# A change to a kernel

A Trainium2 kernel in Tile. Each change is traced through the code before it is run; then its result is given, and at the end why.

## The inputs

From the reference program:

~~~python
kernel_name = 'mk_conv_preact_d2_conv_nchw48_bc757a'
def setup_inputs(seed: int = 0):
    np.random.seed(seed)
    _w = jnp.asarray
    def _rec_inputs():
        import jax
        import jax.numpy as jnp
        _gk = jax.random.key(seed)
        x = -0.0004039 + 1 * jax.random.normal(jax.random.fold_in(_gk, 1), (32, 48, 64, 128), jnp.float32)
        return x
    x = _rec_inputs()
    def _L0_conv_setup():
        import jax, jax.numpy as jnp
        import numpy as np
        B, C, H, W = (32, 48, 64, 128)
        K = 5
        def _conv1d(x, w, b):
            y = jax.lax.conv_general_dilated(x, w, window_strides=(1,), padding=[(2, 2)], dimension_numbers=('NCH', 'OIH', 'NCH'))
            return y + b[None, :, None]
        key = jax.random.key(seed)
        ks = jax.random.split(key, 7)
        s = 0.02
        return {'x': jax.random.normal(ks[0], (B, C, H, W), dtype=jnp.float32), 'down_w': jax.random.normal(ks[1], (C, C, K), dtype=jnp.float32) * s, 'down_b': jax.random.normal(ks[2], (C,), dtype=jnp.float32) * s, 'right_w': jax.random.normal(ks[3], (C, C, K), dtype=jnp.float32) * s, 'right_b': jax.random.normal(ks[4], (C,), dtype=jnp.float32) * s, 'left_w': jax.random.normal(ks[5], (C, C, K), dtype=jnp.float32) * s, 'left_b': jax.random.normal(ks[6], (C,), dtype=jnp.float32) * s}
    _L0_conv_all = _L0_conv_setup()
    _L0_conv_in = {k: v for k, v in _L0_conv_all.items() if k in ('down_w', 'down_b', 'right_w', 'right_b', 'left_w', 'left_b', )}
    del _L0_conv_all
    def _L1_conv_setup():
        import jax, jax.numpy as jnp
        import numpy as np
        B, C, H, W = (32, 48, 64, 128)
        K = 5
        def _conv1d(x, w, b):
            y = jax.lax.conv_general_dilated(x, w, window_strides=(1,), padding=[(2, 2)], dimension_numbers=('NCH', 'OIH', 'NCH'))
            return y + b[None, :, None]
        key = jax.random.key(seed)
        ks = jax.random.split(key, 7)
        s = 0.02
        return {'x': jax.random.normal(ks[0], (B, C, H, W), dtype=jnp.float32), 'down_w': jax.random.normal(ks[1], (C, C, K), dtype=jnp.float32) * s, 'down_b': jax.random.normal(ks[2], (C,), dtype=jnp.float32) * s, 'right_w': jax.random.normal(ks[3], (C, C, K), dtype=jnp.float32) * s, 'right_b': jax.random.normal(ks[4], (C,), dtype=jnp.float32) * s, 'left_w': jax.random.normal(ks[5], (C, C, K), dtype=jnp.float32) * s, 'left_b': jax.random.normal(ks[6], (C,), dtype=jnp.float32) * s}
    _L1_conv_all = _L1_conv_setup()
    _L1_conv_in = {k: v for k, v in _L1_conv_all.items() if k in ('down_w', 'down_b', 'right_w', 'right_b', 'left_w', 'left_b', )}
    del _L1_conv_all
    return {
        "x": x,
        "L0_conv_down_w": _L0_conv_in["down_w"],
        "L0_conv_down_b": _L0_conv_in["down_b"],
        "L0_conv_right_w": _L0_conv_in["right_w"],
        "L0_conv_right_b": _L0_conv_in["right_b"],
        "L0_conv_left_w": _L0_conv_in["left_w"],
        "L0_conv_left_b": _L0_conv_in["left_b"],
        "L1_conv_down_w": _L1_conv_in["down_w"],
        "L1_conv_down_b": _L1_conv_in["down_b"],
        "L1_conv_right_w": _L1_conv_in["right_w"],
        "L1_conv_right_b": _L1_conv_in["right_b"],
        "L1_conv_left_w": _L1_conv_in["left_w"],
        "L1_conv_left_b": _L1_conv_in["left_b"],
    }
~~~

## The kernel

This version passes the check below.

~~~python
from contextlib import ExitStack
import concourse.bass as bass
import concourse.tile as tile
from concourse import mybir
from concourse._compat import with_exitstack
F32 = mybir.dt.float32
AF = mybir.ActivationFunctionType
ALU = mybir.AluOpType
C = 48
ODD = 64
P = ODD + C
TAPS = 5
GROUPS = 16
GN_EPS = 1e-5
G = 4
LANES = 2
NX = 2
DOWN, RIGHT, LEFT = range(3)
SIDES = (slice(0, C), slice(ODD, ODD + C))
@with_exitstack
def kernel_body(
    ctx: ExitStack,
    tc: tile.TileContext,
    x: bass.AP,
    w: bass.AP,
    bias: bass.AP,
    mask: bass.AP,
    out: bass.AP,
):
    nc = tc.nc
    B, _, H, W = x.shape
    HP, WP = H // 2, W // 2
    NCHAINS = B // G
    SEG = 512
    NSEG = HP * W // SEG
    cpool = ctx.enter_context(tc.tile_pool(name="cpool", bufs=1))
    carry_pool = ctx.enter_context(tc.tile_pool(name="carry", bufs=2))
    stat_pool = ctx.enter_context(tc.tile_pool(name="stat", bufs=2))
    dram = ctx.enter_context(tc.tile_pool(name="dram", bufs=1, space=bass.MemoryType.DRAM))
    ps_scan = ctx.enter_context(
        tc.tile_pool(name="ps_scan", bufs=3, space=bass.MemoryType.PSUM)
    )
    ps_stat = ctx.enter_context(
        tc.tile_pool(name="ps_stat", bufs=1, space=bass.MemoryType.PSUM)
    )
    w_sb = cpool.tile([P, 2, 3, 3, P], F32, tag="w_sb", name="w_sb")
    b_sb = cpool.tile([P, 2, 3], F32, tag="b_sb", name="b_sb")
    mask_sb = cpool.tile([P, P], F32, tag="mask_sb", name="mask_sb")
    xts = [
        [cpool.tile([P, HP, W], F32, tag=f"x{i}_{k}", name=f"x{i}_{k}") for k in range(NX)]
        for i in range(LANES)
    ]
    maps = [
        cpool.tile([P, G, WP, 2, HP], F32, tag=f"map{i}", name=f"map{i}")
        for i in range(LANES)
    ]
    lasts = [
        cpool.tile([P, G, WP], F32, tag=f"last{i}", name=f"last{i}") for i in range(LANES)
    ]
    mid = dram.tile([B, C, H, W], F32, tag="mid", name="mid")
    for i, t in enumerate(maps + [xt for lane in xts for xt in lane]):
        eng = nc.vector if i % 2 else nc.gpsimd
        eng.memset(t[32:64], 0.0)
    nc.scalar.dma_start(mask_sb, mask)
    nc.scalar.dma_start(b_sb, bias)
    nc.scalar.dma_start(w_sb, w)
    def rows(ap: bass.AP, b: int, side: int) -> bass.AP:
        return ap[b].rearrange("c (q r) w -> r c q w", r=2)[side]
    def load_x(lane: int, src: bass.AP, b: int) -> bass.AP:
        xt = xts[lane][b % G % NX]
        for side in range(2):
            nc.sync.dma_start(xt[SIDES[side]], rows(src, b, side))
        return xt
    def store_x(dst: bass.AP, b: int, xt: bass.AP):
        for side in range(2):
            nc.sync.dma_start(rows(dst, b, side), xt[SIDES[side]])
    def add_scan(lane: int, j: int, xt: bass.AP):
        nc.gpsimd.tensor_tensor(
            xt, xt, maps[lane][:, j].rearrange("c p r q -> c q (p r)"), ALU.add
        )
    def stats(xt: bass.AP, key: str):
        def small(n, name):
            return stat_pool.tile([P, n], F32, tag=name, name=f"{name}_{key}")
        st = stat_pool.tile([P, NSEG, 6], F32, tag="st", name=f"st_{key}")
        flat = xt.rearrange("c q w -> c (q w)")
        for s in range(NSEG):
            nc.vector.bn_stats(st[:, s, :], flat[:, bass.ts(s, SEG)])
        mv = small(2, "mv")
        nc.vector.bn_aggr(mv, st.rearrange("c s k -> c (s k)"))
        ps = ps_stat.tile([P, 2], F32, tag="ps_stat", name=f"ps_stat_{key}")
        nc.tensor.matmul(ps[:, 0:1], mask_sb, mv[:, 0:1], start=True, stop=True)
        mean = small(1, "mean")
        nc.vector.tensor_copy(mean, ps[:, 0:1])
        dev = small(1, "dev")
        nc.vector.tensor_sub(dev, mv[:, 0:1], mean)
        sq = small(1, "sq")
        nc.vector.scalar_tensor_tensor(sq, dev, dev, mv[:, 1:2], ALU.mult, ALU.add)
        nc.tensor.matmul(ps[:, 1:2], mask_sb, sq, start=True, stop=True)
        var = small(1, "var")
        nc.vector.tensor_scalar(var, ps[:, 1:2], GN_EPS, None, ALU.add)
        std = small(1, "std")
        nc.scalar.activation(std, var, AF.Sqrt)
        r0 = small(1, "r0")
        nc.vector.reciprocal(r0, std)
        t0 = small(1, "t0")
        nc.vector.scalar_tensor_tensor(t0, var, r0, r0, ALU.mult, ALU.mult)
        t1 = small(1, "t1")
        nc.vector.tensor_scalar(t1, t0, -0.5, 1.5, ALU.mult, ALU.add)
        scale = small(1, "scale")
        nc.vector.tensor_mul(scale, r0, t1)
        offset = small(1, "offset")
        nc.vector.scalar_tensor_tensor(offset, mean, -1.0, scale, ALU.mult, ALU.mult)
        return scale, offset
    def normalize(lane: int, j: int, xt: bass.AP, scale: bass.AP, offset: bass.AP):
        view = xt.rearrange("c q (p r) -> c p r q", r=2)
        for hs in range(2):
            hsl = SIDES[hs]
            nc.scalar.activation(
                maps[lane][SIDES[0], j, :, hs, :],
                view[hsl, :, 0, :],
                AF.Identity,
                bias=offset[hsl],
                scale=scale[hsl],
            )
            nc.gpsimd.tensor_scalar(
                maps[lane][SIDES[1], j, :, hs, :],
                view[hsl, :, 1, :],
                scale[hsl],
                offset[hsl],
                ALU.mult,
                ALU.add,
            )
    def step(lane: int, layer: int, way: int, key: str, prev, inp, dst):
        n = prev.shape[2]
        ps = ps_scan.tile([P, G, n], F32, tag=f"ps{lane}", name=f"ps_{key}")
        wt = w_sb[:, layer, way]
        nc.tensor.matmul(ps, wt[:, 1], prev, start=True, stop=False)
        nc.tensor.matmul(
            ps[:, :, 1:n], wt[:, 0], prev[:, :, 0 : n - 1], start=False, stop=False
        )
        nc.tensor.matmul(
            ps[:, :, 0 : n - 1], wt[:, 2], prev[:, :, 1:n], start=False, stop=True
        )
        nc.vector.scalar_tensor_tensor(
            dst, ps, b_sb[:, layer, way : way + 1], inp, ALU.add, ALU.add
        )
    def place(lane: int, h: int, carry: bass.AP):
        q, hs = divmod(h, 2)
        for ws in range(2):
            nc.scalar.copy(maps[lane][SIDES[hs], :, :, ws, q], carry[SIDES[ws]])
    def scan(lane: int, layer: int, key: str, early):
        m, last = maps[lane], lasts[lane]
        def row(h):
            return m[:, :, :, h % 2, h // 2]
        def col(v):
            return m[:, :, v // 2, v % 2, :]
        for h in range(1, H):
            dst = row(h) if h < H - 1 else last
            step(lane, layer, DOWN, f"{key}d{h}", row(h - 1), row(h), dst)
            yield
        place(lane, H - 1, last)
        prev = last
        for h in range(H - 2, -1, -1):
            carry = carry_pool.tile(
                [P, G, WP], F32, tag=f"carry{lane}", name=f"carry_{key}u{h}"
            )
            inp = row(h - 1) if h else last
            step(lane, layer, DOWN, f"{key}u{h}", prev, inp, carry)
            place(lane, h, carry)
            prev = carry
            yield
        for v in range(1, W):
            step(lane, layer, RIGHT, f"{key}r{v}", col(v - 1), col(v), col(v))
            yield
        for v in range(W - 2, -1, -1):
            if v == 24:
                early()
            step(lane, layer, LEFT, f"{key}l{v}", col(v + 1), col(v), col(v))
            yield
    def run_lane(lane: int):
        chains = list(range(lane, NCHAINS, LANES))
        for j in range(G):
            b = chains[0] * G + j
            xt = load_x(lane, x, b)
            normalize(lane, j, xt, *stats(xt, f"x{b}"))
            yield
        for ci, chain in enumerate(chains):
            b0 = chain * G
            for layer, (src, dst) in enumerate(((x, mid), (mid, out))):
                tiles = []
                def fetch():
                    tiles.append(load_x(lane, src, b0 + len(tiles)))
                def early():
                    for _ in range(NX):
                        fetch()
                yield from scan(lane, layer, f"{chain}L{layer}", early)
                for j in range(G):
                    xt, b = tiles[j], b0 + j
                    add_scan(lane, j, xt)
                    store_x(dst, b, xt)
                    yield
                    if layer == 0:
                        normalize(lane, j, xt, *stats(xt, f"m{b}"))
                    elif ci + 1 < len(chains):
                        nb = chains[ci + 1] * G + j
                        xt = load_x(lane, x, nb)
                        normalize(lane, j, xt, *stats(xt, f"x{nb}"))
                    if len(tiles) < G:
                        fetch()
                    yield
    lanes = [run_lane(i) for i in range(LANES)]
    while lanes:
        lanes = [lane for lane in lanes if next(lane, "end") != "end"]
_WAYS = ("down", "right", "left")
def _weights(np, inputs):
    w = np.zeros((P, 2, 3, 3, P), np.float32)
    b = np.zeros((P, 2, 3), np.float32)
    for layer in range(2):
        for way, name in enumerate(_WAYS):
            taps = np.asarray(inputs[f"L{layer}_conv_{name}_w"]).transpose(2, 1, 0)
            bias = np.asarray(inputs[f"L{layer}_conv_{name}_b"])
            for so in range(2):
                b[SIDES[so], layer, way] = bias
                for si in range(2):
                    for d in range(3):
                        k = 2 * (d - 1) + si - so + TAPS // 2
                        if 0 <= k < TAPS:
                            w[SIDES[si], layer, way, d, SIDES[so]] = taps[k]
    return w, b
def _group_mask(np):
    group = np.full(P, -1)
    for s in SIDES:
        group[s] = np.arange(C) // (C // GROUPS)
    same = (group[:, None] == group[None, :]) & (group[:, None] >= 0)
    return np.where(same, np.float32(GROUPS / (2 * C)), np.float32(0))
def kernel(**inputs):
    import numpy as np
    import concourse.bacc as bacc
    from concourse.bass_utils import run_bass_kernel_spmd
    x = np.ascontiguousarray(inputs["x"])
    w, b = _weights(np, inputs)
    arrays = {"in_x": x, "in_w": w, "in_b": b, "in_mask": _group_mask(np)}
    nc = bacc.Bacc("TRN2", target_bir_lowering=False, num_devices=1)
    args = [
        nc.dram_tensor(name, a.shape, mybir.dt.from_np(a.dtype), kind="ExternalInput").ap()
        for name, a in arrays.items()
    ]
    args.append(nc.dram_tensor("out_0", x.shape, F32, kind="ExternalOutput").ap())
    with tile.TileContext(nc) as tc:
        kernel_body(tc, *args)
    r = run_bass_kernel_spmd(nc, [arrays], core_ids=[0])
    return r.results[0]["out_0"]
~~~

## The check

Each version is built for the chip and then run in the instruction-level simulator with its race detector on. The run must end, and the outputs must be finite and agree with the reference within bounds. A version can fail by a data race, a semaphore race, a deadlock, NaN or inf, wrong values, a read of memory that it has not written, or a refusal by the build. The simulator fills memory that was never written with NaN and refuses most reads of bytes that still belong to an earlier tile. Tile gives a tile its slot at its first write; tiles of one tag take their slots in the order in which the code first writes them, while other ready work may be reordered; a deadlock over slots is found when the kernel is built.

## Change 1, to the kernel above

~~~diff
--- before.py
+++ after.py
@@ -12,11 +12,39 @@
 TAPS = 5
 GROUPS = 16
 GN_EPS = 1e-5
-G = 4
-LANES = 2
-NX = 2
+SIDES = (slice(0, C), slice(ODD, ODD + C))
+GB = 8
+HB = GB // 2
+E8 = 8
+FULL = 128
+NG = E8 * C // FULL
+SHIFT = 20
+CH = 2
+RB = 8
 DOWN, RIGHT, LEFT = range(3)
-SIDES = (slice(0, C), slice(ODD, ODD + C))
+LOADS = tuple(slice(a, b) for a, b in ((0, 4), (4, 12), (12, 20))) + tuple(
+    slice(a, min(a + 8, 64)) for a in range(20, 64, 8)
+)
+EARLY = 3
+PRODUCTS = (
+    (0, 0, 0),
+    (0, 1, 0),
+    (1, 0, 0),
+    (1, 1, 0),
+    (2, 0, -1),
+    (2, 1, 0),
+    (1, 2, 0),
+    (0, 2, 1),
+    (2, 2, 0),
+)
+def pieces():
+    for e in range(E8):
+        lo = C * e
+        while lo < C * (e + 1):
+            hi = min(C * (e + 1), (lo // FULL + 1) * FULL)
+            yield e, lo - C * e, hi - C * e, lo // FULL, lo % FULL
+            lo = hi
+PIECES = tuple(pieces())
 @with_exitstack
 def kernel_body(
     ctx: ExitStack,
@@ -29,188 +57,305 @@
 ):
     nc = tc.nc
     B, _, H, W = x.shape
-    HP, WP = H // 2, W // 2
-    NCHAINS = B // G
-    SEG = 512
-    NSEG = HP * W // SEG
+    HP = H // 2
+    NK = W // E8
+    N = NK * GB
+    ROW = NG * N
+    PAIR = W * GB
+    NGRP = B // GB
+    NCH = HP // CH
     cpool = ctx.enter_context(tc.tile_pool(name="cpool", bufs=1))
-    carry_pool = ctx.enter_context(tc.tile_pool(name="carry", bufs=2))
     stat_pool = ctx.enter_context(tc.tile_pool(name="stat", bufs=2))
     dram = ctx.enter_context(tc.tile_pool(name="dram", bufs=1, space=bass.MemoryType.DRAM))
-    ps_scan = ctx.enter_context(
-        tc.tile_pool(name="ps_scan", bufs=3, space=bass.MemoryType.PSUM)
+    ps_row = ctx.enter_context(
+        tc.tile_pool(name="ps_row", bufs=1, space=bass.MemoryType.PSUM)
+    )
+    ps_col = ctx.enter_context(
+        tc.tile_pool(name="ps_col", bufs=2, space=bass.MemoryType.PSUM)
     )
     ps_stat = ctx.enter_context(
         tc.tile_pool(name="ps_stat", bufs=1, space=bass.MemoryType.PSUM)
     )
-    w_sb = cpool.tile([P, 2, 3, 3, P], F32, tag="w_sb", name="w_sb")
-    b_sb = cpool.tile([P, 2, 3], F32, tag="b_sb", name="b_sb")
-    mask_sb = cpool.tile([P, P], F32, tag="mask_sb", name="mask_sb")
-    xts = [
-        [cpool.tile([P, HP, W], F32, tag=f"x{i}_{k}", name=f"x{i}_{k}") for k in range(NX)]
-        for i in range(LANES)
+    def const(shape, name):
+        return cpool.tile(shape, F32, tag=name, name=name)
+    arena = const([FULL, SHIFT * ROW + HP * PAIR], "arena")
+    wd = const([FULL, len(PRODUCTS), FULL], "wd")
+    wc = const([P, 2, 3, P], "wc")
+    bd = const([FULL, 2, NG], "bd")
+    bc = const([P, 2, 3], "bc")
+    mask_sb = const([P, P], "mask_sb")
+    maskp = const([P, NG, FULL], "maskp")
+    last = const([FULL, ROW], "last")
+    nats = [const([P, CH, PAIR], f"nat{i}") for i in range(2)]
+    perms = [const([P, CH, PAIR], f"perm{i}") for i in range(2)]
+    stages = [
+        [dram.tile([H, C, PAIR], F32, tag=f"{k}{g}", name=f"{k}{g}") for g in range(NGRP)]
+        for k in ("xin", "mid")
     ]
-    maps = [
-        cpool.tile([P, G, WP, 2, HP], F32, tag=f"map{i}", name=f"map{i}")
-        for i in range(LANES)
-    ]
-    lasts = [
-        cpool.tile([P, G, WP], F32, tag=f"last{i}", name=f"last{i}") for i in range(LANES)
-    ]
-    mid = dram.tile([B, C, H, W], F32, tag="mid", name="mid")
-    for i, t in enumerate(maps + [xt for lane in xts for xt in lane]):
-        eng = nc.vector if i % 2 else nc.gpsimd
-        eng.memset(t[32:64], 0.0)
+    rows = arena[:, 0 : H * ROW].rearrange("p (h o n) -> p h o n", h=H, o=NG)
+    cols = arena[0:P, SHIFT * ROW :].rearrange(
+        "p (q e k b) -> p q e k b", q=HP, e=E8, k=NK
+    )
+    nc.gpsimd.memset(arena[32:64], 0.0)
+    for t in nats + perms:
+        nc.vector.memset(t[32:64], 0.0)
+    nc.vector.memset(wd, 0.0)
     nc.scalar.dma_start(mask_sb, mask)
-    nc.scalar.dma_start(b_sb, bias)
-    nc.scalar.dma_start(w_sb, w)
-    def rows(ap: bass.AP, b: int, side: int) -> bass.AP:
-        return ap[b].rearrange("c (q r) w -> r c q w", r=2)[side]
-    def load_x(lane: int, src: bass.AP, b: int) -> bass.AP:
-        xt = xts[lane][b % G % NX]
-        for side in range(2):
-            nc.sync.dma_start(xt[SIDES[side]], rows(src, b, side))
-        return xt
-    def store_x(dst: bass.AP, b: int, xt: bass.AP):
-        for side in range(2):
-            nc.sync.dma_start(rows(dst, b, side), xt[SIDES[side]])
-    def add_scan(lane: int, j: int, xt: bass.AP):
-        nc.gpsimd.tensor_tensor(
-            xt, xt, maps[lane][:, j].rearrange("c p r q -> c q (p r)"), ALU.add
-        )
-    def stats(xt: bass.AP, key: str):
-        def small(n, name):
-            return stat_pool.tile([P, n], F32, tag=name, name=f"{name}_{key}")
-        st = stat_pool.tile([P, NSEG, 6], F32, tag="st", name=f"st_{key}")
-        flat = xt.rearrange("c q w -> c (q w)")
-        for s in range(NSEG):
-            nc.vector.bn_stats(st[:, s, :], flat[:, bass.ts(s, SEG)])
-        mv = small(2, "mv")
-        nc.vector.bn_aggr(mv, st.rearrange("c s k -> c (s k)"))
-        ps = ps_stat.tile([P, 2], F32, tag="ps_stat", name=f"ps_stat_{key}")
-        nc.tensor.matmul(ps[:, 0:1], mask_sb, mv[:, 0:1], start=True, stop=True)
-        mean = small(1, "mean")
-        nc.vector.tensor_copy(mean, ps[:, 0:1])
-        dev = small(1, "dev")
-        nc.vector.tensor_sub(dev, mv[:, 0:1], mean)
-        sq = small(1, "sq")
-        nc.vector.scalar_tensor_tensor(sq, dev, dev, mv[:, 1:2], ALU.mult, ALU.add)
-        nc.tensor.matmul(ps[:, 1:2], mask_sb, sq, start=True, stop=True)
-        var = small(1, "var")
-        nc.vector.tensor_scalar(var, ps[:, 1:2], GN_EPS, None, ALU.add)
-        std = small(1, "std")
+    nc.scalar.dma_start(bc, bias)
+    for e, c0, c1, o, p0 in PIECES:
+        nc.scalar.dma_start(bd[p0 : p0 + c1 - c0, :, o], bias[c0:c1, :, DOWN])
+        nc.scalar.dma_start(maskp[:, o, p0 : p0 + c1 - c0], mask[:, c0:c1])
+    def load_row_weights(layer: int, eng):
+        for eo, a0, a1, o, m0 in PIECES:
+            for k in range(TAPS):
+                shift, ei = divmod(eo + k - TAPS // 2, E8)
+                d, si = divmod(k, 2)
+                for e, c0, c1, i, p0 in PIECES:
+                    if e == ei:
+                        eng.dma_start(
+                            wd[
+                                p0 : p0 + c1 - c0,
+                                PRODUCTS.index((i, o, shift)),
+                                m0 : m0 + a1 - a0,
+                            ],
+                            w[SIDES[si], layer, DOWN, d, SIDES[0]][c0:c1, a0:a1],
+                        )
+    def load_col_weights(layer: int, eng):
+        eng.dma_start(wc, w[:, layer, RIGHT : LEFT + 1])
+    def stat_tile(n, name, key, parts=P):
+        return stat_pool.tile([parts, n], F32, tag=name, name=f"{name}_{key}")
+    def collect(st, j: int, t, key: str):
+        for b in range(GB):
+            nc.vector.bn_stats(st[:, b, j, :], t[:, b])
+    def scaling(st, key: str):
+        mv = stat_tile(2 * GB, "mv", key).rearrange("p (b k) -> p b k", k=2)
+        for b in range(GB):
+            nc.vector.bn_aggr(mv[:, b], st[:, b].rearrange("p j k -> p (j k)"))
+        ps = ps_stat.tile([FULL, NG + 1, 2 * GB], F32, tag="ps_stat", name=f"ps_{key}")
+        nc.tensor.matmul(ps[0:P, NG, 0:GB], mask_sb, mv[:, :, 0], start=True, stop=True)
+        pair = stat_tile(2 * GB, "pair", key)
+        nc.vector.tensor_copy(pair[:, 0:GB], mv[:, :, 0])
+        dev = stat_tile(GB, "dev", key)
+        nc.vector.tensor_tensor(dev, mv[:, :, 0], ps[0:P, NG, 0:GB], ALU.subtract)
+        sq = stat_tile(GB, "sq", key)
+        nc.vector.tensor_tensor(sq, dev, dev, ALU.mult)
+        nc.vector.tensor_tensor(pair[:, GB:], sq, mv[:, :, 1], ALU.add)
+        for o in range(NG):
+            nc.tensor.matmul(ps[:, o], maskp[:, o], pair, start=True, stop=True)
+        def small(name):
+            t = stat_tile(NG * GB, name, key, FULL)
+            return t.rearrange("p (o b) -> p o b", o=NG)
+        var = small("var")
+        nc.vector.tensor_scalar(var, ps[:, 0:NG, GB:], GN_EPS, None, ALU.add)
+        mean = small("mean")
+        nc.vector.tensor_copy(mean, ps[:, 0:NG, 0:GB])
+        std = small("std")
         nc.scalar.activation(std, var, AF.Sqrt)
-        r0 = small(1, "r0")
+        r0 = small("r0")
         nc.vector.reciprocal(r0, std)
-        t0 = small(1, "t0")
-        nc.vector.scalar_tensor_tensor(t0, var, r0, r0, ALU.mult, ALU.mult)
-        t1 = small(1, "t1")
-        nc.vector.tensor_scalar(t1, t0, -0.5, 1.5, ALU.mult, ALU.add)
-        scale = small(1, "scale")
-        nc.vector.tensor_mul(scale, r0, t1)
-        offset = small(1, "offset")
+        t0 = small("t0")
+        nc.vector.tensor_tensor(t0, var, r0, ALU.mult)
+        t1 = small("t1")
+        nc.vector.tensor_tensor(t1, t0, r0, ALU.mult)
+        t2 = small("t2")
+        nc.vector.tensor_scalar(t2, t1, -0.5, 1.5, ALU.mult, ALU.add)
+        scale = small("scale")
+        nc.vector.tensor_tensor(scale, r0, t2, ALU.mult)
+        offset = small("offset")
         nc.vector.scalar_tensor_tensor(offset, mean, -1.0, scale, ALU.mult, ALU.mult)
         return scale, offset
-    def normalize(lane: int, j: int, xt: bass.AP, scale: bass.AP, offset: bass.AP):
-        view = xt.rearrange("c q (p r) -> c p r q", r=2)
-        for hs in range(2):
-            hsl = SIDES[hs]
-            nc.scalar.activation(
-                maps[lane][SIDES[0], j, :, hs, :],
-                view[hsl, :, 0, :],
-                AF.Identity,
-                bias=offset[hsl],
-                scale=scale[hsl],
+    def prepare(g: int):
+        st = stat_pool.tile([P, GB, NCH, 6], F32, tag="st", name=f"st_x{g}", bufs=1)
+        for j in range(NCH):
+            nat, perm = nats[j % 2], perms[j % 2]
+            h0 = 2 * CH * j
+            nat = nat.rearrange("p r n -> p (r n)").rearrange("p (b n) -> p b n", b=GB)
+            for s in range(2):
+                h = h0 + s * CH
+                nc.sync.dma_start(
+                    nat[SIDES[s]],
+                    x[g * GB : (g + 1) * GB, :, h : h + CH].rearrange(
+                        "b c h w -> c b (h w)"
+                    ),
+                )
+            collect(st, j, nat, f"x{g}_{j}")
+            nat = nat.rearrange("p b (r k e) -> p r e k b", r=CH, e=E8)
+            perm5 = perm.rearrange("p r (e k b) -> p r e k b", e=E8, k=NK)
+            for r in range(CH):
+                nc.gpsimd.tensor_copy(perm5[:, r], nat[:, r])
+            for s in range(2):
+                h = h0 + s * CH
+                nc.sync.dma_start(
+                    stages[0][g][h : h + CH].rearrange("h c n -> c h n"), perm[SIDES[s]]
+                )
+            yield
+        return scaling(st, f"x{g}")
+    def fetch(layer: int, g: int, j: int, scale, offset):
+        hs = LOADS[j]
+        src = stages[layer][g][hs].rearrange("h c (e n) -> e c h n", e=E8)
+        for e, c0, c1, o, p0 in PIECES:
+            nc.sync.dma_start(rows[p0 : p0 + c1 - c0, hs, o], src[e][c0:c1])
+        view = rows[:, hs].rearrange("p h o (k b) -> p o b h k", b=GB)
+        for o in range(NG):
+            for b in range(GB):
+                nc.scalar.activation(
+                    view[:, o, b],
+                    view[:, o, b],
+                    AF.Identity,
+                    bias=offset[:, o, b : b + 1],
+                    scale=scale[:, o, b : b + 1],
+                )
+    def hand_over(j: int):
+        qs = slice(RB // 2 * j, RB // 2 * (j + 1))
+        for r in range(2):
+            src = rows[:, RB * j : RB * (j + 1)].rearrange("p (q r) o n -> r o p q n", r=2)
+            dst = cols[SIDES[r], qs].rearrange("p q e k b -> e p q (k b)")
+            for e, c0, c1, o, p0 in PIECES:
+                nc.sync.dma_start(dst[e][c0:c1], src[r, o][p0 : p0 + c1 - c0])
+    def residual(layer: int, g: int, q: int, i: int, st):
+        nat, perm = nats[i % 2], perms[i % 2]
+        src = stages[layer][g].rearrange("(q r) c n -> r c q n", r=2)
+        for r in range(2):
+            nc.sync.dma_start(nat[SIDES[r]], src[r, :, q : q + CH])
+        res = cols[:, q : q + CH].rearrange("p q e k b -> p q (e k b)")
+        if layer == 0:
+            nc.gpsimd.tensor_tensor(res, res, nat, ALU.add)
+            dst = stages[1][g].rearrange("(q r) c n -> r c q n", r=2)
+            for r in range(2):
+                nc.sync.dma_start(dst[r, :, q : q + CH], res[SIDES[r]])
+            collect(
+                st,
+                i,
+                cols[:, q : q + CH].rearrange("p q e k b -> p b (q e k)"),
+                f"m{g}_{i}",
             )
-            nc.gpsimd.tensor_scalar(
-                maps[lane][SIDES[1], j, :, hs, :],
-                view[hsl, :, 1, :],
-                scale[hsl],
-                offset[hsl],
-                ALU.mult,
-                ALU.add,
+        else:
+            for t in range(CH):
+                nc.gpsimd.tensor_tensor(
+                    perm[:, t].rearrange("p (b k e) -> p b k e", b=GB, k=NK),
+                    cols[:, q + t].rearrange("p e k b -> p b k e"),
+                    nat[:, t].rearrange("p (e k b) -> p b k e", e=E8, k=NK),
+                    ALU.add,
+                )
+                for r in range(2):
+                    nc.sync.dma_start(
+                        out[g * GB : (g + 1) * GB, :, 2 * (q + t) + r].rearrange(
+                            "b c w -> c b w"
+                        ),
+                        perm[SIDES[r], t].rearrange("p (b w) -> p b w", b=GB),
+                    )
+    def row_step(layer: int, key: str, prev, inp, dst):
+        ps = [
+            ps_row.tile([FULL, N], F32, tag=f"row{o}", name=f"row{o}_{key}")
+            for o in range(NG)
+        ]
+        left = [sum(1 for p in PRODUCTS if p[1] == o) for o in range(NG)]
+        seen = [0] * NG
+        for n, (i, o, s) in enumerate(PRODUCTS):
+            seen[o] += 1
+            a, b = max(0, -s) * GB, N - max(0, s) * GB
+            nc.tensor.matmul(
+                ps[o][:, a:b],
+                wd[:, n],
+                prev[:, i, a + s * GB : b + s * GB],
+                start=seen[o] == 1,
+                stop=seen[o] == left[o],
             )
-    def step(lane: int, layer: int, way: int, key: str, prev, inp, dst):
-        n = prev.shape[2]
-        ps = ps_scan.tile([P, G, n], F32, tag=f"ps{lane}", name=f"ps_{key}")
-        wt = w_sb[:, layer, way]
+            if seen[o] == left[o]:
+                nc.vector.scalar_tensor_tensor(
+                    dst[:, o], ps[o], bd[:, layer, o : o + 1], inp[:, o], ALU.add, ALU.add
+                )
+    def col_step(layer: int, way: int, half: int, key: str, v0: int, v1: int):
+        def col(v):
+            k, e = divmod(v, E8)
+            return cols[:, :, e, k, half * HB : (half + 1) * HB]
+        prev, dst = col(v0), col(v1)
+        ps = ps_col.tile([P, HP, HB], F32, tag=f"col{half}", name=f"col_{key}")
+        wt = wc[:, way - RIGHT]
         nc.tensor.matmul(ps, wt[:, 1], prev, start=True, stop=False)
         nc.tensor.matmul(
-            ps[:, :, 1:n], wt[:, 0], prev[:, :, 0 : n - 1], start=False, stop=False
+            ps[:, 1:HP], wt[:, 0], prev[:, 0 : HP - 1], start=False, stop=False
         )
         nc.tensor.matmul(
-            ps[:, :, 0 : n - 1], wt[:, 2], prev[:, :, 1:n], start=False, stop=True
+            ps[:, 0 : HP - 1], wt[:, 2], prev[:, 1:HP], start=False, stop=True
         )
         nc.vector.scalar_tensor_tensor(
-            dst, ps, b_sb[:, layer, way : way + 1], inp, ALU.add, ALU.add
+            dst, ps, bc[:, layer, way : way + 1], dst, ALU.add, ALU.add
         )
-    def place(lane: int, h: int, carry: bass.AP):
-        q, hs = divmod(h, 2)
-        for ws in range(2):
-            nc.scalar.copy(maps[lane][SIDES[hs], :, :, ws, q], carry[SIDES[ws]])
-    def scan(lane: int, layer: int, key: str, early):
-        m, last = maps[lane], lasts[lane]
-        def row(h):
-            return m[:, :, :, h % 2, h // 2]
-        def col(v):
-            return m[:, :, v // 2, v % 2, :]
+    passes = [(layer, g) for layer in range(2) for g in range(NGRP)]
+    coeffs = {}
+    mid_stats = {}
+    def drive(gen, key):
+        coeffs[key] = yield from gen
+    def drain(n: int):
+        layer, g = passes[n]
+        st = None
+        if layer == 0:
+            st = stat_pool.tile([P, GB, NCH, 6], F32, tag="st", name=f"st_m{g}", bufs=1)
+        first = (H - SHIFT) * ROW // (CH * PAIR) + 1
+        order = list(range(first)) + list(range(NCH - 1, first - 1, -1))
+        for i, j in enumerate(order):
+            residual(layer, g, CH * j, i, st)
+            yield
+        if layer == 0:
+            coeffs[1, g] = scaling(st, f"m{g}")
+    def scans(n: int):
+        layer, g = passes[n]
+        key = f"{layer}{g}"
         for h in range(1, H):
-            dst = row(h) if h < H - 1 else last
-            step(lane, layer, DOWN, f"{key}d{h}", row(h - 1), row(h), dst)
-            yield
-        place(lane, H - 1, last)
-        prev = last
+            row_step(layer, f"{key}d{h}", rows[:, h - 1], rows[:, h], rows[:, h])
+            yield "down", h
+        nc.gpsimd.tensor_copy(last, rows[:, H - 1].rearrange("p o n -> p (o n)"))
+        end = last.rearrange("p (o n) -> p o n", o=NG)
         for h in range(H - 2, -1, -1):
-            carry = carry_pool.tile(
-                [P, G, WP], F32, tag=f"carry{lane}", name=f"carry_{key}u{h}"
+            row_step(
+                layer, f"{key}u{h}", rows[:, h + 1], rows[:, h - 1] if h else end, rows[:, h]
             )
-            inp = row(h - 1) if h else last
-            step(lane, layer, DOWN, f"{key}u{h}", prev, inp, carry)
-            place(lane, h, carry)
-            prev = carry
-            yield
+            if h % RB == 0:
+                hand_over(h // RB)
+            yield "up", h
         for v in range(1, W):
-            step(lane, layer, RIGHT, f"{key}r{v}", col(v - 1), col(v), col(v))
-            yield
+            for half in range(2):
+                col_step(layer, RIGHT, half, f"{key}r{v}{half}", v - 1, v)
+            yield "right", v
         for v in range(W - 2, -1, -1):
-            if v == 24:
-                early()
-            step(lane, layer, LEFT, f"{key}l{v}", col(v + 1), col(v), col(v))
-            yield
-    def run_lane(lane: int):
-        chains = list(range(lane, NCHAINS, LANES))
-        for j in range(G):
-            b = chains[0] * G + j
-            xt = load_x(lane, x, b)
-            normalize(lane, j, xt, *stats(xt, f"x{b}"))
-            yield
-        for ci, chain in enumerate(chains):
-            b0 = chain * G
-            for layer, (src, dst) in enumerate(((x, mid), (mid, out))):
-                tiles = []
-                def fetch():
-                    tiles.append(load_x(lane, src, b0 + len(tiles)))
-                def early():
-                    for _ in range(NX):
-                        fetch()
-                yield from scan(lane, layer, f"{chain}L{layer}", early)
-                for j in range(G):
-                    xt, b = tiles[j], b0 + j
-                    add_scan(lane, j, xt)
-                    store_x(dst, b, xt)
-                    yield
-                    if layer == 0:
-                        normalize(lane, j, xt, *stats(xt, f"m{b}"))
-                    elif ci + 1 < len(chains):
-                        nb = chains[ci + 1] * G + j
-                        xt = load_x(lane, x, nb)
-                        normalize(lane, j, xt, *stats(xt, f"x{nb}"))
-                    if len(tiles) < G:
-                        fetch()
-                    yield
-    lanes = [run_lane(i) for i in range(LANES)]
-    while lanes:
-        lanes = [lane for lane in lanes if next(lane, "end") != "end"]
+            for half in range(2):
+                col_step(layer, LEFT, half, f"{key}l{v}{half}", v + 1, v)
+            yield "left", v
+    load_row_weights(0, nc.scalar)
+    load_col_weights(0, nc.scalar)
+    for _ in drive(prepare(0), (0, 0)):
+        pass
+    for j in range(len(LOADS)):
+        fetch(0, 0, j, *coeffs[0, 0])
+    for n, (layer, g) in enumerate(passes):
+        nxt = passes[n + 1] if n + 1 < len(passes) else None
+        left_over = drain(n - 1) if n else None
+        ahead = None
+        if nxt and nxt[0] == 0:
+            ahead = drive(prepare(nxt[1]), nxt)
+        for stage, i in scans(n):
+            if stage in ("down", "up") and left_over:
+                t = i if stage == "down" else 2 * H - 2 - i
+                if t <= 27:
+                    due = t % 3 == 0
+                else:
+                    due = t % 6 == 0
+                if due and next(left_over, "end") == "end":
+                    left_over = None
+                if stage == "down" and n and t % 8 == 2 and EARLY + t // 8 < len(LOADS):
+                    fetch(layer, g, EARLY + t // 8, *coeffs[layer, g])
+            if stage == "right":
+                if ahead and i % 7 == 0 and next(ahead, "end") == "end":
+                    ahead = None
+                if i == 1 and nxt and nxt[0] != layer:
+                    load_row_weights(nxt[0], nc.sync)
+            if stage == "left" and nxt and i % 32 == 31 and i < 96:
+                fetch(*nxt, 2 - i // 32, *coeffs[nxt])
+        if nxt and nxt[0] != layer:
+            load_col_weights(nxt[0], nc.sync)
+    for _ in drain(len(passes) - 1):
+        pass
 _WAYS = ("down", "right", "left")
 def _weights(np, inputs):
     w = np.zeros((P, 2, 3, 3, P), np.float32)
~~~

### Trace

1. The diff, hunk by hunk.
- Constants: `GB=8`, `NG=3`, `SHIFT=20`, `CH=2`, `RB=8`, nine `LOADS` slices, nine `PRODUCTS`, ten `PIECES`.
- Sizes: `N=128`, `ROW=384`, `PAIR=1024`, `NGRP=4`, `NCH=16`.
- Pools: `ps_row` (3 tags, 1 slot each), `ps_col` (2 tags, 2 slots each), `ps_stat` (1). `stat_pool` keeps `bufs=2`. `arena` holds the overlapping views `rows` and `cols`. Eight DRAM stages are added.
- Setup: memsets, piecewise DMAs into `bd`, `maskp`, `wd`, one DMA into `wc`.
- `scaling` returns tiles of tags `scale` and `offset`.
- `prepare`, `fetch`, `hand_over` and `residual` move data among `nats`, `perms`, `stages` and `arena`.
- `row_step` and `col_step` replace `step`.
- Driver: eight passes, all of layer 0 and then all of layer 1, with `coeffs` kept across passes.

2. Does the space fit? PSUM takes 3 + 4 + 1 = 8 banks of 8. SBUF bytes per partition:
- `arena` (7680 + 32768) × 4 = 161792
- `nats` and `perms` 4 × 8192 = 32768
- `wd` 4608, `wc` 2688, `maskp` 1536, `last` 1536, `mask_sb` 448, `bd` and `bc` 32 each: 10880
- `st` 8 × 16 × 6 × 4 = 3072
- `mv`, `pair`, `dev`, `sq` in two slots: 384
- nine `small` tags × 96 × 2 = 1728

The total is 210624 against about 208 KiB = 212992. With every small tile rounded to 128 bytes it is 212096, still inside.

3. Does `PRODUCTS.index((i, o, shift))` always find its entry? Group 0 holds `e` 0, 1 and part of 2. Group 1 holds the rest of 2, then 3, 4 and part of 5. Group 2 holds the rest.
- `o=0` reads positions −2..4: (2,0,−1), (0,0,0), (1,0,0).
- `o=1` reads 0..7: (0,1,0), (1,1,0), (2,1,0).
- `o=2` reads 3..9: (1,2,0), (2,2,0), (0,2,1).

All nine are listed. `divmod(k, 2)` inverts `k = 2*d + si` of `_weights` for `so=0`, so the taps match.

4. Accumulation flags in `row_step`. The first product for each `o` has `s=0`, so `start=True` covers columns 0:128. Each `o` has its own tag and bank, so no start clears another group's bits. In `scaling` every matmul has `start=True, stop=True` and nothing accumulates.

5. Operands. GpSimd touches only SBUF. `dev` takes one PSUM input. The partition offsets 48, 96, 16 and 112 from `PIECES` appear only in DMAs. `bd[p0 : p0 + c1 - c0, :, o]` has a last step of 3 elements on both sides. The Trainium skill, "DMA: Bandwidth & Descriptors", says such a pattern lowers to one descriptor per element, here at most 96. The builder's own check on this DMA, and the signature that takes `bufs=1` in `stat_pool.tile`, are not among the printed lines.

6. Is every `coeffs` key present when read? `prepare` yields 16 times, so 17 calls of `next` finish it. `i % 7 == 0` gives 18 chances, at i = 7..126. The left scan fetches j = 0, 1, 2 at i = 95, 63, 31, after that.
`drain` has `first = 16896 // 2048 + 1 = 9`. It steps at t = 3, 6, …, 27 (chunks 0..8), then t = 30, 36, …, 66 (chunks 15..9), and calls `scaling` at t = 72. `left_over` is therefore alive for the fetches at t = 2, 10, …, 42. No key is missing.

7. How many `scale` tiles are live at once? `scale = small("scale")` goes through `stat_pool.tile([parts, n], F32, tag=name, ...)` with two slots. `passes` runs (0,0), (0,1), (0,2), (0,3), (1,0), and on. First writes in code order, with last readers:
- [0,0]: written in the prologue, read by the prologue fetches. Slot A, then free.
- [0,1]: pass 0 right scan, last read at pass 1, t = 42. Slot B.
- [1,0]: `coeffs[1, g] = scaling(st, f"m{g}")` at pass 1, t = 72. Its readers are `fetch(*nxt, ...)` in the left scan of pass 3 and the fetches of pass 4. Slot A is held until then.
- [0,2]: pass 1 right scan, last read at pass 2, t = 42. Slot B.
- [1,1]: pass 2, t = 72, read in passes 4 and 5. Slot B is held.
- [0,3]: `prepare(3)` in the right scan of pass 2 needs a third slot.

Can slot A be freed sooner by reordering? The last readers of [1,0] are the activations of `fetch(1, 0, 8)` on `rows[:, 60:64]`. They follow, on the same `arena` bytes, the row steps of pass 3. Those steps read rows normalised with `scale=scale[:, o, b : b + 1]` of [0,3]. So [0,3] needs the release of [1,0], and that release needs pass 3, which needs [0,3]. The readers of [1,1] lie later still. The tag `offset` forms the same cycle. No schedule breaks it, and a deadlock over slots is found at the build.

8. The overlap of `rows` and `cols`. Chunk j of `cols` starts at element 7680 + 2048j, and row h at 384h.
- t = 10: rows 28:36 cover chunks 1 and 2, drained at t = 6 and 9.
- t = 18: rows 36:44 cover chunks 3 and 4, drained at t = 12 and 15.
- t = 42: rows 60:64 end in chunk 8, drained at t = 27.
- t = 2: `fetch(layer, g, 3)` writes rows 20:28, elements 7680..10752, which is chunk 0 and half of chunk 1. Their `residual` calls come at t = 3 and t = 6.

In code order the fetch at t = 2 overwrites scan results before they are read. Tile orders these accesses, so the result would be finite wrong values, not a race.

9. `hand_over(7)` at h = 56 (t = 70) writes chunks 15 and 14, drained at t = 30 and 36. `hand_over(4)` at t = 94 writes chunks 8 and 9, drained by t = 66. `hand_over(2)` at h = 16 lands on rows 41..51, already handed over. `hand_over(0)` lands on rows 20..30 after the last row step.

10. Unwritten bytes. Partitions 48..63 of `arena`, `nats` and `perms` are zeroed by the memsets on `[32:64]`. `PIECES` cover all 128 partitions of `rows`, `bd` and all columns of `maskp`. `wd` is zeroed whole. Partitions 112..127 are read only through `rows`, after a fetch.

11. Weighing. Two faults follow from the printed lines. The slot cycle of step 7 is certain on every schedule and is met while the kernel is built, before any instruction is simulated. The overwrite of step 8 is also certain, but it would show only in the outputs of a finished run. The open points of step 5 could stop the build sooner, but no printed line shows a refusal. The forecast is a deadlock over the two `scale` and `offset` slots.

Verdict before the run: it deadlocks (chance of passing: 2 in 100).

### Result

The version deadlocked.

~~~text
DeadlockException: Deadlock detected!
Tile scale_x3_15072 (needed by I-15073, InstTensorTensor from kernel.py::163) is waiting for a slot of tag 'scale' of pool 'stat' (bufs=2); all of that tag's slots are held by scale_m0_7259, scale_m1_12668.
If the tiles on a line above must be live at the same time, raise bufs= for their tag or give some of them another tag.
  line 394, in kernel: with tile.TileContext(nc) as tc:
~~~

## Trying a fix

Step 7 names it: `scale_x3` wants a slot while `scale_m0` and `scale_m1` hold both (`bufs=2`). Three coefficient sets, hence three `scale` and three `offset` slots, must live together. Step 8's overwrite also needs mending: fetch at `t % 8 == 6`, once chunks 0 and 1 are drained.

~~~diff
--- before.py
+++ after.py
@@ -143,6 +143,8 @@
         for o in range(NG):
             nc.tensor.matmul(ps[:, o], maskp[:, o], pair, start=True, stop=True)
-        def small(name):
-            t = stat_tile(NG * GB, name, key, FULL)
+        def small(name, bufs=2):
+            t = stat_pool.tile(
+                [FULL, NG * GB], F32, tag=name, name=f"{name}_{key}", bufs=bufs
+            )
             return t.rearrange("p (o b) -> p o b", o=NG)
         var = small("var")
@@ -160,7 +162,7 @@
         t2 = small("t2")
         nc.vector.tensor_scalar(t2, t1, -0.5, 1.5, ALU.mult, ALU.add)
-        scale = small("scale")
+        scale = small("scale", 3)
         nc.vector.tensor_tensor(scale, r0, t2, ALU.mult)
-        offset = small("offset")
+        offset = small("offset", 3)
         nc.vector.scalar_tensor_tensor(offset, mean, -1.0, scale, ALU.mult, ALU.mult)
         return scale, offset
@@ -344,5 +346,5 @@
                 if due and next(left_over, "end") == "end":
                     left_over = None
-                if stage == "down" and n and t % 8 == 2 and EARLY + t // 8 < len(LOADS):
+                if stage == "down" and n and t % 8 == 6 and EARLY + t // 8 < len(LOADS):
                     fetch(layer, g, EARLY + t // 8, *coeffs[layer, g])
             if stage == "right":
~~~

Live sets peak at three: m0, m1, x3, then m0, m1, m2, then m1, m2, m3. Rounded space grows by 256 bytes to 212352, below about 208 KiB. Fetches at t = 6, 14, 22, 30, 38, 46 follow the drains they need, last at t = 6, 9, 15, 18, 24, 27, and precede the steps at rows 20, 28 and on. The tight space and a hidden numerical slip remain the risks. Chance of passing: 85 in 100.

The patched version passed the check.

The pass confirms that three slots end the wait within the space. It does not test the `scale` and `offset` hunks apart, nor the move of the fetch to `t % 8 == 6`. The patch cures the fault and keeps the pass order. It gives up 256 rounded bytes and four row steps of lead for each fetch made during the down scan. The patched version was not run on a chip.

## Why change 1 failed

The rule, stated by the check's text and the message: tiles of one tag that must be live together may not outnumber its `bufs`. In the passing kernel `normalize` read each `scale` straight after `stats`, so none outlived a scan. A second rule covers step 8: Tile orders overlapping accesses as the code writes them, so a view may be refilled only after the code's last read of the bytes beneath it.

On a chip. The build stops while the instructions are being ordered, so no program exists and nothing reaches a chip.

The trace in hindsight. Step 7 decided it, and its account of the holders and of the waiter holds. The doubts of step 5 did not stop the build: the patched version passed with the `bd` DMA and the `bufs=1` of `st` unchanged. The matching cycle on `offset` was not run alone. The overwrite of step 8 was never run by itself either, because the deadlock came before any simulation and the one patch mended both; it rests on the order of the code.

To carry over. When a change keeps pool tiles alive longer than before, list each tile of the tag with its first write and last reader, and compare the largest number live at once with that tag's `bufs`.
